# A change to a kernel

A Trainium2 kernel in raw Bass. Each change is traced through the code before it is run; then its result is given, and at the end why.

## The inputs

From the reference program:

~~~python
kernel_name = 'mk_gnn_preln_d4_gnn_r32_5a6da7'
~~~

The reference program's inputs, by name, type and shape:

~~~text
x: float32 [50000, 128]
src: int32 [25000]
dst: int32 [25000]
edge_attr_4: float32 [25000, 4]
L0_gnn_a_i: float32 [128]
L0_gnn_a_j: float32 [128]
L0_gnn_W: float32 [128, 128]
L1_gnn_agg_W: float32 [128, 128]
L1_gnn_agg_b: float32 [128]
L1_gnn_edge_W1: float32 [4, 128]
L1_gnn_edge_b1: float32 [128]
L1_gnn_edge_W2: float32 [128, 1]
L1_gnn_edge_b2: float32 [1]
L1_gnn_upd_W1: float32 [256, 128]
L1_gnn_upd_b1: float32 [128]
L1_gnn_upd_W2: float32 [128, 128]
L1_gnn_upd_b2: float32 [128]
L1_gnn_ln_g: float32 [128]
L1_gnn_ln_b: float32 [128]
L1_gnn_res_W: float32 [128, 128]
L2_gnn_W: float32 [128, 128]
L3_gnn_eps: float32 [1]
L3_gnn_W1: float32 [128, 256]
L3_gnn_b1: float32 [256]
L3_gnn_W2: float32 [256, 128]
L3_gnn_b2: float32 [128]
~~~

## The kernel

This version passes the check below. Parts that the changes do not touch are left out, as marked.

~~~python
from contextlib import ExitStack, contextmanager
import concourse.bass as bass
from concourse import mybir
F32 = mybir.dt.float32
BF16 = mybir.dt.bfloat16
I32 = mybir.dt.int32
ALU = mybir.AluOpType
ACT = mybir.ActivationFunctionType
N = 50000
E = 25000
D = 128
P = 128
ET = -(-E // P)
EP = ET * P
K = 4
EG = ET // K
GC = P * K
PN = P
GN = PN * K
NG = -(-N // GN)
NPAD = NG * GN
# ... lines 22 to 27 left out
DUMP = W * K * P
# ... lines 29 to 32 left out
DW = D + 4
def ds(start, size):
    return bass.ds(start, size)
class Steps:
    def __init__(self, eng, sem, base, passed, between=()):
        self.eng, self.sem, self.value, self.passed, self.between = eng, sem, base, passed, list(between)
# ... lines 39 to 50 left out
    def __init__(self, t_, name, n, rows=P):
# ... lines 52 to 57 left out
def roots(dve, step, s, last, lo, hi):
    step(last)
    dve.sem_inc(step.passed, 1)
# ... lines 61 to 73 left out
def over(eng, n, unroll, ahead, body):
    loops = (n - ahead) // unroll
    for g in range(unroll):
        body(g, g, 0)
    with eng.Fori(1, loops) as i:
        for b in range(unroll):
            body(unroll * i + b, b, i)
    for g in range(unroll * loops, n):
        body(g, g % unroll, g // unroll)
def wait(eng, s, value):
    if not isinstance(value, int) or value > 0:
        eng.wait_ge(s, value)
def there(g, n):
    return not isinstance(g, int) or 0 <= g < n
def program(nc, a, out):
    with ExitStack() as whole:
        bank = [whole.enter_context(nc.psum_tensor(f"bank{i}", [128, 512], F32)) for i in range(8)]
        def sb(name, shape, dt=F32, ctx=whole):
            return ctx.enter_context(nc.sbuf_tensor(name, shape, dt))
        def dram(name, rows, width=D):
            return nc.dram_tensor(name, (rows, width), F32, kind="Internal").ap()
        agg0 = dram("agg0", N + DUMP + 1)
        agg1 = dram("agg1", NPAD, DW)
# ... lines 97 to 109 stand in the diff
                prepare(nc, a, sem, sb, bank, ident, src_t, end_t)
                m_dst = esb("m_dst", [P, ET * D])
                si = esb("si", [P, ET])
                sj = esb("sj", [P, ET])
                alpha = esb("alpha", [P, ET])
                src_p = esb("src_p", [P, ET], I32)
                dst_p = esb("dst_p", [P, ET], I32)
                src_k = esb("src_k", [P, ET], I32)
# ... lines 118 to 124 stand in the diff
                scatter_by_source(nc, a, sem, sb, bank, ident, agg0, m_dst, alpha, src_k, later, spare, ew_t, share, wrow)
# ... lines 126 to 134 stand in the diff
    with ExitStack() as ctx:
        known, kept = {}, {}
        def sem(name, pool=False):
            mine = kept if pool else known
            if name not in mine:
                mine[name] = (whole if pool else ctx).enter_context(nc.semaphore(name))
            return mine[name]
# ... lines 142 to 163 left out
class Runs:
# ... lines 165 to 168 left out
        self.row = {n: t_("row_" + n, [1, 128]) for n in
                    ("k0", "kl", "cont", "on", "g_on", "g_cont", "onb", "g_onb", "g_contb", "edge", "run", "enter")}
        self.rows_s, self.cols_s, self.bank, self.jobs, self.served = sem("s_rows"), sem("s_cols"), bank, [], 0
    def to_row(self, dve, step, dst_row, col):
        step(dve.tensor_copy(self.cols[:, :], col))
        dve.sem_inc(self.rows_s, 1)
# ... lines 175 to 177 left out
    def to_col(self, dve, step):
        dve.sem_inc(self.rows_s, 1)
# ... lines 180 to 183 left out
        key, same, gate, gate_b, row = self.key, self.same, self.gate, self.gate_b, self.row
# ... lines 185 to 205 left out
        row, r = self.row, {n: x_[0:1, 0:P] for n, x_ in self.row.items()}
# ... lines 207 to 214 left out
        row, r = self.row, {n: x_[0:1, 0:P] for n, x_ in self.row.items()}
# ... lines 216 to 224 left out
        row, f, r = self.row, self.f, {n: x_[0:1, 0:P] for n, x_ in self.row.items()}
# ... lines 226 to 234 left out
    def serve(self, pe, ident):
        for n in range(self.served, len(self.jobs)):
            pe.wait_ge(self.rows_s, n + 1)
            if self.jobs[n] == "row":
                pe.transpose(self.bank[6][0:1, 0:P], self.cols[:, 0:1], ident[0:P, 0:P]).then_inc(self.cols_s, 1)
            else:
                pe.transpose(self.bank[7][0:P, 0:1], self.row["enter"][0:1, 0:P], ident[0:1, 0:1]).then_inc(self.cols_s, 1)
        self.served = len(self.jobs)
def prepare(nc, a, sem, sb, bank, ident, src_t, end_t):
    with ExitStack() as ctx:
        loaded, made, step_s = sem("p_loaded"), sem("p_made"), sem("p_step")
        dst_i, nxt_i = sb("dst_i", [P, ET], I32, ctx), sb("nxt_i", [P, ET], I32, ctx)
        key, nxt, isend, tmp = (sb(n, [P, ET], F32, ctx) for n in ("key", "nxt", "isend", "tmp"))
        with nc.Block() as block:
            @block.sync
            def _(sp):
                sp.dma_start(dst_i[:, :], a["dst_t"]).then_inc(loaded, 16)
                sp.dma_start(nxt_i[:, :], a["nxt_t"]).then_inc(loaded, 16)
                sp.dma_start(src_t[:, :], a["src_t"]).then_inc(loaded, 16)
            @block.gpsimd
            def _(pool):
                pool.memset(ident[:, :], 0.0).then_inc(made, 1)
                pool.wait_ge(made, 1)
                pool.affine_select(out=ident[:, :], in_=ident[:, :], compare_op=ALU.not_equal, fill=1.0,
                                   base=0, pattern=[[-1, 128]], channel_multiplier=1).then_inc(made, 1)
            @block.vector
            def _(dve):
                step = Steps(dve, step_s, 0, None)
                dve.wait_ge(loaded, 48)
                dve.tensor_copy(key[:, :], dst_i[:, :])
                step(dve.tensor_copy(nxt[:, :], nxt_i[:, :]))
# ... lines 266 to 272 stand in the diff
        R = 4
        xg = [t_(f"xg{b}", [P, 2 * K, D]) for b in range(R)]
# ... lines 275 to 277 left out
        cur = [t_(f"cur{b}", [P, 2 * K], I32) for b in range(R)]
# ... lines 279 to 283 left out
        w1 = t_("w1", [4, D])
# ... lines 285 to 290 stand in the diff
        gathered = [sem(f"a_gathered{b}", pool=True) for b in range(R)]
        attr = [sem(f"a_attr{b}") for b in range(2)]
        made_w, turned, evac, prod, kept = (sem("a_" + s) for s in ("made_w", "turned", "evac", "prod", "kept"))
        stashed = [sem(f"a_stashed{b}") for b in range(R)]
# ... lines 295 to 301 stand in the diff
            @block.sync
            def _(sp):
                row = lambda n: a[n].rearrange("(o d) -> o d", o=1)
                sp.dma_start(src_p[:, :], a["src"].rearrange("(p t) -> p t", t=ET)).then_inc(consts, 16)
                sp.dma_start(dst_p[:, :], a["dst"].rearrange("(p t) -> p t", t=ET)).then_inc(consts, 16)
                sp.dma_start(src_k[:, :], a["src_k"].rearrange("(p t) -> p t", t=ET)).then_inc(consts, 16)
                sp.dma_start(dst_k[:, :], a["dst_k"].rearrange("(p t) -> p t", t=ET)).then_inc(consts, 16)
# ... lines 309 to 311 left out
                sp.dma_start(b1[:, :], a["L1_gnn_edge_b1"].rearrange("(d o) -> d o", o=1)).then_inc(consts, 16)
# ... lines 313 to 318 stand in the diff
                    sp.dma_start(agg0[NPAD + r * REST:NPAD + (r + n) * REST, :].rearrange("(p r) d -> p (r d)", r=n), zeros[0:REST, 0:n * D]).then_inc(filled, 16)
                def stash(j, b, i):
                    sp.wait_ge(gathered[b], 128 * (i + 1))
                    sp.dma_start(xs.rearrange("(p t) d -> p t d", t=ET)[:, ds(j * K, K), :], xg[b][:, K:2 * K, :]).then_inc(stashed[b], 16)
# ... lines 323 to 338 stand in the diff
            def _(pool):
                pool.memset(zeros[:, :], 0.0).then_inc(zeroed, 1)
                pool.wait_ge(consts, 176)
                def gather(j, b, i):
                    wait(pool, relued, 2 * K * (j - R + 1))
                    pool.sem_inc(passed, 1)
                    wait(pool, stashed[b], 16 * i)
                    pool.sem_inc(passed, 1)
                    pool.wait_ge(staged, 2 * j + 2)
                    pool.sem_inc(passed, 1)
                    for k in range(2 * K):
                        pool.indirect_dma_start(
                            out=xg[b][:, k, :], out_offset=None, in_=a["x"][:, :],
                            in_offset=bass.IndirectOffsetOnAxis(ap=cur[b][:, k:k + 1], axis=0)).then_inc(gathered[b], 16)
                over(pool, EG, R, 1, gather)
            @block.vector
            def _(dve):
# ... lines 356 to 363 left out
                def stage(j, b):
                    dve.tensor_copy(cur[b][:, 0:K], dst_p[:, ds(j * K, K)]).then_inc(staged, 1)
                    dve.tensor_copy(cur[b][:, K:2 * K], src_p[:, ds(j * K, K)]).then_inc(staged, 1)
                def scores(j, b, i, between=()):
                    c = b % 2
                    step = Steps(dve, step_s, j * STATS, passed, between)
                    dve.wait_ge(gathered[b], 128 * (i + 1))
# ... lines 371 to 377 left out
                def group(j, b, i):
# ... lines 379 to 387 left out
                    dve.tensor_copy(si[:, ds(j * K, K)], sc[c][:, 0:K])
                    dve.tensor_copy(sj[:, ds(j * K, K)], sc[c][:, K:2 * K]).then_inc(copied, 1)
                for b in range(R):
                    stage(b, b)
                dve.tensor_tensor(wi[:, :], w0[:, :], ident[:, :], ALU.add).then_inc(made_w, 1)
                step = Steps(dve, runs_s, 0, None)
# ... lines 394 to 399 stand in the diff
                over(dve, EG, R, R + 2, group)
            @block.scalar
            def _(act):
                act.wait_ge(consts, 176)
                def relu(j, b, i):
# ... lines 405 to 408 left out
                    for k in range(2 * K):
                        act.activation(hs[c][:, k, :], xg[b][:, k, :], ACT.Relu, bias=ln[c].nmr[:, k:k + 1],
# ... lines 411 to 415 left out
                    act.activation(ht[c][:, :], bank[3][:, 0:GC], ACT.Copy).then_inc(evac, 1)
                    if there(j - 1, EG):
                        keep(j - 1, 1 - c)
                def keep(j, c):
                    act.wait_ge(prod, j + 1)
                    act.activation(m_dst[:, ds(j * K * D, K * D)], bank[4 + c][0:P, 0:K * D], ACT.Copy).then_inc(kept, 1)
# ... lines 422 to 490 left out
def scatter_by_source(nc, a, sem, sb, bank, ident, agg0, m_dst, alpha, src_p, later, spare, ew_t, share, wrow):
    with ExitStack() as ctx:
        t_ = lambda name, shape, dt=F32: sb("b_" + name, shape, dt, ctx)
        R, T = 3, 4
# ... lines 495 to 504 left out
        step_s, first, msgs, summed, totals, indices = (
            sem("b_" + s) for s in ("step", "first", "msgs", "summed", "totals", "indices"))
# ... lines 507 to 511 left out
        passed = sem("passed")
# ... lines 513 to 646 left out
def layer1_edges(nc, a, sem, sb, bank, ident, agg0, xs, x1, agg1, wrow, src_t, end_t, gates):
    with ExitStack() as ctx:
        t_ = lambda name, shape, dt=F32: sb("e_" + name, shape, dt, ctx)
        R, S, B = 6, 3, 4
        ring, two, three = range(R), range(2), range(S)
        w, wa, bias = t_("w", [D, D]), t_("wa", [D, D]), t_("bias", [D, 1])
        from_i = [t_(f"from_i{b}", [P, K], I32) for b in ring]
# ... lines 654 to 656 left out
        ga, xr = ([t_(f"{n}{b}", [P, K, D]) for b in ring] for n in ("ga", "xr"))
# ... lines 658 to 661 left out
        res = [t_(f"res{b}", [P, K, DW]) for b in three]
        mark = t_("mark", [P, EG, K])
        gathered = [sem(f"e_gathered{b}", pool=True) for b in ring]
        written = [sem(f"e_written{b}", pool=True) for b in three]
        rows_in, nodes_in, nodes_out = ([sem(f"e_{n}{b}") for b in ring] for n in ("rows_in", "nodes_in", "nodes_out"))
        keys_in, weights_in = ([sem(f"e_{n}{b}") for b in two] for n in ("keys_in", "weights_in"))
        consts, from_set, to_set, gated, gelued, added, step_s, stats, relued, turned, evac, prod, silued, weighed, scanned, back, results = (
# ... lines 669 to 672 left out
        passed = sem("passed")
        flat = lambda t: t[:, :, :].rearrange("p k d -> p (k d)")
        gelu_bank = lambda b, n: bank[(4, 5, 7)[(2 * b + n) % 3]]
        half = lambda t, n: t[:, n * K:(n + 1) * K, :].rearrange("p k d -> p (k d)")
        NR = 2 * GN
        rows8 = lambda ap, j: ap[ds(j * NR, NR), :].rearrange("(p k) d -> p k d", k=2 * K)
        real = (N - (EG - 1) * NR) // (2 * K)
        assert EG * NR == NPAD and real * 2 * K == N - (EG - 1) * NR
        with nc.Block(no_gpsimd_drain=True) as block:
            @block.sync
            def _(sp):
# ... lines 684 to 689 left out
                def load_rows(j, b):
                    wait(sp, relued, j - R + 1)
                    sp.dma_start(xr[b][:, :, :], xs[ds(j * GC, GC), :].rearrange("(k p) d -> p k d", p=P)).then_inc(rows_in[b], 16)
# ... lines 693 to 727 left out
            def _(pool):
                def gather(j, b):
# ... lines 730 to 733 left out
                    for k in range(K):
                        pool.indirect_dma_start(
                            out=ga[b][:, k, :], out_offset=None, in_=agg0[0:N, :],
                            in_offset=bass.IndirectOffsetOnAxis(ap=from_i[b][:, k:k + 1], axis=0)).then_inc(gathered[b], 16)
# ... lines 738 to 765 left out
            def _(dve):
# ... lines 767 to 775 left out
                def add(j, b, i):
# ... lines 777 to 881 left out
            def _(pe):
# ... lines 883 to 892 left out
                def turn_back(j, b):
                    pe.wait_ge(scanned, j + 1)
                    wait(pe, results, j - 1)
# ... lines 896 to 909 left out
                over(pe, EG, R, 2, group)
# ... lines 911 to 922 left out
    dve.tensor_copy(split[64:65, :], part[64:65, :]).then_inc(made, 1)
# ... lines 924 to 930 stand in the diff
        NQ, NR, K2 = NG // 2, 2 * GN, 2 * K
# ... lines 932 to 935 left out
        b2, part = t_("b2", [65, D]), t_("part", [65, D])
# ... lines 937 to 942 stand in the diff
        ht = [t_(f"ht{b}", [D, GN]) for b in range(O)]
        early = [Stats(t_, f"early{b}", K2) for b in range(3)]
        ln = [Stats(t_, f"ln{b}", 2 * K2) for b in two]
        loaded = [sem(f"d_loaded{b}") for b in ring]
        stored = [sem(f"d_stored{b}") for b in range(Z)]
# ... lines 948 to 954 stand in the diff
        rows8 = lambda ap, q: ap[ds(q * NR, NR), :].rearrange("(p k) d -> p k d", k=K2)
        def halves(eng, ahead, body):
            def both(q, b, i):
                for n in two:
                    body(2 * q + n, q, b, n, i)
            over(eng, NQ, R, ahead, both)
        with nc.Block(no_gpsimd_drain=True) as block:
            @block.sync
            def _(sp):
                def load(q, b):
                    sp.dma_start(x[b][:, :, :], rows8(x1, q)).then_inc(loaded[b], 16)
                    sp.dma_start(ag[b][:, :, :], rows8(agg1, q)).then_inc(loaded[b], 16)
                def move(q, b, i):
                    sp.wait_ge(sums, 2 * (q + 1))
                    sp.sem_inc(passed, 1)
                    sp.wait_ge(marked, q + 1)
# ... lines 971 to 976 stand in the diff
                sp.dma_start(b2[:, :], row("L1_gnn_upd_b2", 65)).then_inc(b2_in, 16)
# ... lines 978 to 980 left out
                sp.dma_start(wr[:, :], a["L1_gnn_res_W"]).then_inc(consts, 16)
# ... lines 982 to 1004 stand in the diff
                    for k in range(0, K2, 2):
                        last = moments(dve, s, k, x[b][:, k:k + 2, :])
                    return last
                def finish(q, b, i):
# ... lines 1009 to 1012 left out
                    wait(dve, stored[b % Z], 16 * (2 * i + b // Z))
                    for n in two:
                        dve.tensor_tensor(half(z[b % Z], n), half(x[b], n), shift[:, :, :], ALU.add).then_inc(shifted, 1)
                    for n in two:
                        dve.wait_ge(scaled, 2 * q + n + 1)
                        dve.wait_ge(shifted, 2 * q + n + 1)
                        zn = half(z[b % Z], n)
                        dve.tensor_tensor(zn, zn, yn[(2 * b + n) % O][:, :, :], ALU.add).then_inc(sums, 1)
                def group(q, b, i):
                    s, lo = ln[b % 2], (0 if there(q + 3, NQ) else K2)
                    wait(dve, normed, 2 * q + 4 if there(q + 1, NQ) else 2 * NQ)
                    wait(dve, onormed, 2 * q - 2)
                    if there(q + 3, NQ):
                        dve.wait_ge(loaded[(b + 3) % R], 32 * (i + (b + 3) // R + 1))
# ... lines 1027 to 1037 left out
                for b in range(3):
                    dve.wait_ge(loaded[b], 32)
# ... lines 1040 to 1051 left out
            def _(act):
# ... lines 1053 to 1060 left out
                def evacuate(g, b, n):
                    act.wait_ge(turned, g + 1)
                    wait(act, mo, g - O + 1)
                    act.activation(ht[(2 * b + n) % O][:, :], bank[n][:, 0:GN], ACT.Copy).then_inc(evac, 1)
# ... lines 1065 to 1068 left out
                def out_normalize(g, q, b, n):
# ... lines 1070 to 1072 left out
                    for k in range(K):
                        m = K2 + n * K + k
# ... lines 1075 to 1080 stand in the diff
                        evacuate(g + 1, (b + (n + 1) // 2) % R, (n + 1) % 2)
                    if there(g + 2, NG):
# ... lines 1083 to 1088 stand in the diff
                evacuate(0, 0, 0)
                halves(act, 1, body)
# ... lines 1091 to 1096 stand in the diff
                    pe.wait_ge(normed, g + 1)
                    wait(pe, evac, g - 1)
                    for k in range(K):
                        last = pe.transpose(bank[n][:, k * P:(k + 1) * P], h[n][:, k, :], ident[:, :])
                    last.then_inc(turned, 1)
                def hidden(g, b, n):
# ... lines 1103 to 1105 left out
                    for k in range(K):
                        last = pe.matmul(bank[2 + n][:, k * P:(k + 1) * P], ag[b][:, n * K + k, 0:D], ident[:, :],
# ... lines 1108 to 1132 left out
class Node3:
# ... lines 1134 to 1147 left out
    def make(self, dve, scale_w1):
        step = Steps(dve, self.made_s, 0, None)
        dve.wait_ge(self.consts, self.N_CONSTS)
        step(dve.tensor_scalar(self.eps1[:, :], self.eps1[:, :], 1.0, None, ALU.add))
# ... lines 1152 to 1157 left out
    def outer(self, pe, o, ut, vt):
        for k in range(K):
            pe.matmul(o[0:P, k * D:(k + 1) * D], ut[:, k * P:(k + 1) * P], self.w2[:, 0, :], start=False, stop=False)
        for k in range(K):
# ... lines 1162 to 1178 stand in the diff
        run = [t_(f"run{b}", [D, GC]) for b in two]
        res = [t_(f"res{b}", [P, K, DW]) for b in three]
        nh = [t_(f"nh{b}", [P, 2 * K, D]) for b in two]
# ... lines 1182 to 1187 stand in the diff
            sem("m_" + n) for n in ("w_in", "from_set", "cleared", "step", "stats", "relued", "turned",
                                    "scanned", "back", "results"))
        nrelued, nturned, nevac, nmm, nrelu2, nout, nsums = (
            sem("m_" + n) for n in ("nrelued", "nturned", "nevac", "nmm", "nrelu2", "nout", "nsums"))
        passed = sem("passed")
        flat = lambda ap: ap.rearrange("p k d -> p (k d)")
        half = lambda tile, n: tile[:, n * K:(n + 1) * K, 0:D]
        NR = 2 * GN
        rows8 = lambda ap, j: ap[ds(j * NR, NR), :].rearrange("(p k) d -> p k d", k=2 * K)
        real = (N - (EG - 1) * NR) // (2 * K)
        full = real // 16 * 16
        assert EG * NR == NPAD and real * 2 * K == N - (EG - 1) * NR and 0 < full < real
        with nc.Block(no_gpsimd_drain=True) as block:
            @block.sync
# ... lines 1202 to 1207 stand in the diff
                def store(j, b):
                    sp.wait_ge(nsums, 2 * (j + 1))
                    if isinstance(j, int) and j == EG - 1:
                        for lo, hi in ((0, full), (full, real)):
                            sp.dma_start(out[j * NR + lo * 2 * K:j * NR + hi * 2 * K, :].rearrange("(p k) d -> p k d", k=2 * K),
                                         z[b % S][lo:hi, :, :]).then_inc(stored[b % S], 16)
                    else:
                        sp.dma_start(rows8(out, j), z[b % S][:, :, :]).then_inc(stored[b % S], 16)
                def move(j, b, i):
                    if there(j - 1, EG):
                        store(j - 1, (b - 1) % R)
# ... lines 1219 to 1230 stand in the diff
                for b in three:
                    sp.wait_ge(stored[b], 16 * (len(range(b, EG, S)) + (b == (EG - 1) % S)))
                    sp.wait_ge(kept[b], 16 * len(range(b, EG, S)))
            @block.gpsimd
            def _(pool):
                def gather(j, b):
                    wait(pool, results, j - R + 1)
# ... lines 1238 to 1244 stand in the diff
                def group(j, b, i):
                    if there(j + B, EG):
# ... lines 1247 to 1249 left out
                for b in three:
                    pool.memset(res[b][:, :, D:DW], 0.0).then_inc(cleared, 1)
                over(pool, EG, R, R, group)
# ... lines 1253 to 1259 stand in the diff
                    wait(dve, relued, j - 1)
                    wait(dve, nrelued, 2 * (j - 1))
# ... lines 1262 to 1268 stand in the diff
                    step(roots(dve, step, s, last, 0, 3 * K))
                    minus_mean_over_root(dve, s, 0, 3 * K).then_inc(stats, 1)
                    step.rest()
                def add_nodes(j, b, i, n):
                    wait(dve, stored[b % S], 16 * (2 * i + b // S))
                    dve.wait_ge(nout, 2 * j + n + 1)
                    dve.scalar_tensor_tensor(half(z[b % S], n), bank[6 + n][0:P, 0:K * D].rearrange("p (k d) -> p k d", k=K), 0.0,
# ... lines 1276 to 1283 stand in the diff
                    wait(dve, scanned, j)
                    before = run[(b - 1) % 2][:, GC - 1:GC] if there(j - 1, EG) else 0.0
                    dve.tensor_tensor_scan(run[b % 2][:, :], gates[:, ds(j * GC, GC)], bank[b % 2][:, 0:GC], before,
                                           ALU.mult, ALU.add).then_inc(scanned, 1)
                def group(j, b, i):
# ... lines 1289 to 1299 left out
                    if there(j - 1, EG):
                        add_rows(j - 1, b_, i_)
# ... lines 1302 to 1308 stand in the diff
                dve.tensor_copy(src_f[:, :], src_t[:, :])
                statistics(0, 0, 0, [])
                statistics(1, 1, 0, [])
                dve.wait_ge(cleared, S)
                over(dve, EG, R, B, group)
                last = EG - 1
                step = Steps(dve, step_s, EG * STATS, passed)
                step(dve.scalar_tensor_tensor(none[:, :], marks[:, :], 0.0, src_f[:, :], ALU.is_equal, ALU.mult))
                dve.tensor_tensor(where_t[:, :], none[:, :], marks[:, :], ALU.add)
# ... lines 1318 to 1321 left out
            def _(act):
# ... lines 1323 to 1336 left out
                def node_evacuate(j, n):
                    act.wait_ge(nturned, 2 * j + n + 1)
                    wait(act, nmm, 2 * (j - 1) + n + 1)
                    act.activation(nt[n][:, :], bank[3][:, 0:GC], ACT.Copy).then_inc(nevac, 1)
# ... lines 1341 to 1363 left out
            def _(pe):
# ... lines 1365 to 1380 left out
                def turn(j, b):
                    pe.wait_ge(relued, j + 1)
                    wait(pe, scanned, j - 1)
                    for k in range(K):
                        last = pe.transpose(bank[b % 2][:, k * P:(k + 1) * P], h[b % 2][:, k, :], ident[:, :])
                    last.then_inc(turned, 1)
                def sums_times_w(j, b):
                    pe.wait_ge(scanned, j + 1)
                    wait(pe, results, j)
# ... lines 1390 to 1392 left out
                def group(j, b, i):
# ... lines 1394 to 1400 left out
                        turn_nodes(j + 1, (b + 1) % R, 0)
# ... lines 1402 to 1408 stand in the diff
                outer(EG - 1, 1)
                sums_times_w(EG - 1, (EG - 1) % R)
def layer3(nc, a, sem, sb, bank, ident, table, xe, share, out, where_t, end_t, gates):
    with ExitStack() as ctx:
        t_ = lambda name, shape, dt=F32: sb("n_" + name, shape, dt, ctx)
        R, S, B = 6, 3, 4
        HT = ET // 2
        two, three = range(2), range(S)
        n3 = Node3(t_, sem, "n_")
        share_r, share_t = t_("share_r", [HT, 2, P]), t_("share_t", [P, ET])
        from_i = [t_(f"from_i{b}", [P, K], I32) for b in range(R)]
        to_i = [t_(f"to_i{b}", [P, K], I32) for b in three]
        xg = [t_(f"xg{b}", [P, K, DW]) for b in range(R)]
        xd = [t_(f"xd{b}", [P, K, DW]) for b in range(R)]
# ... lines 1423 to 1425 left out
        res = [t_(f"res{b}", [P, K, D]) for b in three]
        gathered = [sem(f"n_gathered{b}", pool=True) for b in range(R)]
        written = [sem(f"n_written{b}", pool=True) for b in three]
        rows_in = [sem(f"n_rows_in{b}") for b in range(R)]
        share_in, share_turned, share_set, from_set, to_set, step_s, stats, relued, turned, scanned, rst, mm, relu2, mo, results = (
            sem("n_" + n) for n in ("share_in", "share_turned", "share_set", "from_set", "to_set", "step", "stats", "relued", "turned",
                                    "scanned", "rst", "mm", "relu2", "mo", "results"))
        passed = sem("passed")
        flat = lambda ap: ap.rearrange("p k d -> p (k d)")
        N_STATS = STATS + 1
        with nc.Block(no_gpsimd_drain=True) as block:
            @block.sync
            def _(sp):
                def load_rows(j, b):
                    wait(sp, results, j - R + 1)
                    sp.dma_start(xd[b][:, :, :], xe[ds(j * GC, GC), :].rearrange("(p k) d -> p k d", k=K)).then_inc(rows_in[b], 16)
# ... lines 1442 to 1444 left out
                sp.dma_start(share_r[:, :, :], share.rearrange("(h q p) -> q h p", h=2, p=P)).then_inc(share_in, 16)
# ... lines 1446 to 1450 left out
            def _(pool):
                def gather(j, b):
                    wait(pool, relued, j - R + 1)
                    pool.sem_inc(passed, 1)
                    pool.wait_ge(from_set, j + 1)
                    pool.sem_inc(passed, 1)
                    for k in range(K):
                        pool.indirect_dma_start(
                            out=xg[b][:, k, :], out_offset=None, in_=table[:, :],
                            in_offset=bass.IndirectOffsetOnAxis(ap=from_i[b][:, k:k + 1], axis=0)).then_inc(gathered[b], 16)
# ... lines 1461 to 1545 left out
            def _(act):
                def relu(j, b):
# ... lines 1548 to 1550 left out
                    for k in range(2 * K):
                        rows = xg[b][:, k, 0:D] if k < K else xd[b][:, k - K, 0:D]
# ... lines 1553 to 1567 left out
            def _(pe):
# ... lines 1569 to 1579 left out
                def outer(j, b):
                    wait(pe, results, j - 1)
# ... lines 1582 to 1598 left out
                over(pe, EG, R, 1, group)
_INS = ['x', 'src', 'dst', 'L0_gnn_a_i', 'L0_gnn_a_j', 'L0_gnn_W', 'L1_gnn_agg_W', 'L1_gnn_agg_b', 'L1_gnn_edge_W1',
# ... lines 1601 to 1603 left out
def kernel(**inputs):
    import numpy as _np
# ... lines 1606 to 1609 left out
    laid = {name: _np.ascontiguousarray(inputs[name]) for name in _INS}
    pad = lambda v, c: _np.concatenate([v, _np.full((EP - E,) + v.shape[1:], c, v.dtype)])
    laid['src_k'], laid['dst_k'] = pad(laid['src'], NOWHERE), pad(laid['dst'], NOWHERE)
    laid['src'], laid['dst'] = pad(laid['src'], 0), pad(laid['dst'], 0)
# ... lines 1614 to 1621 stand in the diff
    laid['w2t'] = _np.ascontiguousarray(_np.asarray(inputs['L2_gnn_W']).T)
    arrays, aps = {}, {}
    for name, v in laid.items():
        arrays[f"in_{name}"] = v
        aps[name] = nc.dram_tensor(f"in_{name}", v.shape, _mybir.dt.from_np(v.dtype), kind="ExternalInput").ap()
    out = nc.dram_tensor("out_x", (N, D), F32, kind="ExternalOutput").ap()
    program(nc, aps, out)
    r = _run(nc, [arrays], core_ids=[0])
    return r.results[0]["out_x"]
~~~

## The check

Each version is built for the chip and then run in the instruction-level simulator with its race detector on. The run must end, and the outputs must be finite and agree with the reference within bounds. A version can fail by a data race, a semaphore race, a deadlock, NaN or inf, wrong values, a read of memory that it has not written, or a refusal by the build. The simulator fills memory that was never written with NaN and refuses most reads of bytes that still belong to an earlier tile. The race detector takes semaphore waits and drains, with what follows from them, as order. Queue order serves between TensorE's matmuls and transposes, except in the row-tile case below; on another engine it does not order a compute instruction's write after an earlier compute instruction's read, whatever the distance. It also counts as data races, when nothing orders them, two engines on one PSUM bank and 32-partition quadrant, reads included; two matmuls from different row tiles of one tiling mode into one bank and quadrant; and two Pool instructions in which different Q7 cores both read or both write the same 16 partitions, the cores being counted from each operand's start partition. A wait on an engine's compute instruction covers its earlier compute instructions. Most reads of SBUF or PSUM bytes last written under another tensor's name are refused, padding included.

## Change 1, to the kernel above

~~~diff
--- before.py
+++ after.py
@@ -97,13 +97,15 @@
         x1 = dram("x1", NPAD)
         table = dram("table", NPAD + EP, DW)
         x2, xe = table[0:NPAD, :], table[NPAD:NPAD + EP, :]
-        xs = dram("xs", EP)
+        xs, xd = dram("xs", EP), dram("xd", EP)
+        need = nc.dram_tensor("need", (EG,), I32, kind="Internal").ap()
         share = nc.dram_tensor("share", (EP,), F32, kind="Internal").ap()
         wrow = nc.dram_tensor("wrow", (EP,), F32, kind="Internal").ap()
         ident = sb("ident", [128, 128])
         src_t = sb("src_t", [P, ET], I32)
         end_t = sb("end_t", [P, ET], I32)
         where_t = sb("where_t", [P, ET], I32)
+        need_t = sb("need_t", [1, EG], I32)
         with semaphores(nc, whole) as sem:
             with ExitStack() as ctx:
                 esb = lambda name, shape, dt=F32: sb(name, shape, dt, ctx)
@@ -118,7 +120,7 @@
                 dst_k = esb("dst_k", [P, ET], I32)
                 ew_t = esb("ew_t", [P, ET])
                 runs = Runs(lambda n, shape: esb("s_" + n, shape), sem, bank)
-                edge_rows(nc, a, sem, sb, bank, ident, agg0, agg1, xs, m_dst, si, sj, src_p, dst_p, src_k, dst_k, ew_t, runs, share)
+                edge_rows(nc, a, sem, sb, bank, ident, agg0, agg1, xs, m_dst, si, sj, src_p, dst_p, src_k, dst_k, ew_t, runs, share, need, need_t, table)
                 later = esb("later", [P, 3, P])
                 spare = esb("spare_rows", [P, ET])
                 softmax(nc, sem, sb, bank, ident, si, sj, runs, alpha, later, spare)
@@ -126,9 +128,9 @@
         gates = sb("gates", [P, EP], BF16)
         with semaphores(nc, whole) as sem:
             layer1_edges(nc, a, sem, sb, bank, ident, agg0, xs, x1, agg1, wrow, src_t, end_t, gates)
-            layer1_nodes(nc, a, sem, sb, bank, ident, x1, agg1, x2)
+            layer1_nodes(nc, a, sem, sb, bank, ident, x1, agg1, x2, xd, need_t)
         with semaphores(nc, whole, last=True) as sem:
-            layer2(nc, a, sem, sb, bank, ident, x2, xe, out, src_t, where_t, gates)
+            layer2(nc, a, sem, sb, bank, ident, x2, xd, xe, out, src_t, where_t, gates)
             layer3(nc, a, sem, sb, bank, ident, table, xe, share, out, where_t, end_t, gates)
 @contextmanager
 def semaphores(nc, whole, last=False):
@@ -266,7 +268,7 @@
                 step(dve.tensor_tensor(isend[:, :], key[:, :], nxt[:, :], ALU.not_equal))
                 step(dve.scalar_tensor_tensor(tmp[:, :], key[:, :], float(SKIP), isend[:, :], ALU.subtract, ALU.mult))
                 step(dve.tensor_scalar(end_t[:, :], tmp[:, :], float(SKIP), None, ALU.add))
-def edge_rows(nc, a, sem, sb, bank, ident, agg0, agg1, xs, m_dst, si, sj, src_p, dst_p, src_k, dst_k, ew_t, runs, share):
+def edge_rows(nc, a, sem, sb, bank, ident, agg0, agg1, xs, m_dst, si, sj, src_p, dst_p, src_k, dst_k, ew_t, runs, share, need, need_t, table):
     with ExitStack() as ctx:
         t_ = lambda name, shape, dt=F32: sb("a_" + name, shape, dt, ctx)
         zeros = t_("zeros", [PN, FILL * DW])
@@ -285,6 +287,8 @@
         b1 = t_("b1", [D, 1])
         w2 = t_("w2", [D, 1])
         b2 = t_("b2", [P, 1])
+        top_i, top_f, top = t_("top_i", [EG, GC], I32), t_("top_f", [EG, GC]), t_("top", [EG, 1])
+        need_i = t_("need_i", [EG, 1], I32)
         at = [t_(f"at{b}", [4, GC]) for b in range(2)]
         hid = [t_(f"hid{b}", [D, GC]) for b in range(2)]
         consts, zeroed, filled = sem("a_consts"), sem("a_zeroed"), sem("a_filled")
@@ -295,7 +299,7 @@
         staged, stats, relued, dots, copied, step_s, hid_mm, hid_done, ew_mm = (
             sem("a_" + s) for s in ("staged", "stats", "relued", "dots", "copied", "step", "hid_mm", "hid_done", "ew_mm"))
         passed = sem("passed")
-        counted, counted_out, runs_s = (sem("a_" + n) for n in ("counted", "counted_out", "runs_s"))
+        counted, counted_out, needs_in, runs_s, tops_in = (sem("a_" + n) for n in ("counted", "counted_out", "needs_in", "runs_s", "tops_in"))
         REST = 80
         assert EG * FILL * P == NPAD and (N + DUMP - NPAD) % REST == 0
         with nc.Block() as block:
@@ -313,6 +317,7 @@
                 sp.dma_start(w2[:, :], a["L1_gnn_edge_W2"]).then_inc(consts, 16)
                 sp.dma_start(b2[:, :], row("L1_gnn_edge_b2").broadcast_to([P, 1])).then_inc(consts, 16)
                 sp.dma_start(w0[:, :], a["L0_gnn_W"]).then_inc(consts, 16)
+                sp.dma_start(top_i[:, :], a["dst"].rearrange("(g e) -> g e", e=GC)).then_inc(tops_in, 16)
                 sp.wait_ge(zeroed, 1)
                 for r in range(0, (N + DUMP - NPAD) // REST, FILL):
                     n = min(FILL, (N + DUMP - NPAD) // REST - r)
@@ -323,16 +328,20 @@
                 def supply(j, b, i):
                     wait(sp, hid_mm, j - 1)
                     sp.dma_start(at[b % 2][:, :], a["attr"][:, ds(j * GC, GC)]).then_inc(attr[b % 2], 16)
-                    for agg, width in ((agg0, D), (agg1, DW)):
+                    for agg, width in ((agg0, D), (agg1, DW), (table, DW)):
                         sp.dma_start(agg[ds(j * P * FILL, P * FILL), :].rearrange("(p r) d -> p (r d)", r=FILL), zeros[:, 0:FILL * width]).then_inc(filled, 16)
                     if there(j - 1, EG):
                         stash(j - 1, (b - 1) % R, i if b else i - 1)
+                    if isinstance(j, int) and j == R - 1:
+                        sp.wait_ge(counted, 1)
+                        sp.dma_start(share.rearrange("(p t) -> p t", t=ET), runs.f[:, :]).then_inc(counted_out, 16)
+                        sp.dma_start(need.rearrange("(g o) -> g o", o=1), need_i[:, :]).then_inc(counted_out, 16)
                 over(sp, EG, R, 1, supply)
                 stash(EG - 1, (EG - 1) % R, (EG - 1) // R)
-                sp.wait_ge(counted, 1)
-                sp.dma_start(share.rearrange("(p t) -> p t", t=ET), runs.f[:, :]).then_inc(counted_out, 16)
-                sp.wait_ge(counted_out, 16)
-                sp.wait_ge(filled, (2 * EG + 3) * 16)
+                sp.wait_ge(counted_out, 32)
+                sp.dma_start(need_t[:, :], need.rearrange("(o g) -> o g", o=1)).then_inc(needs_in, 16)
+                sp.wait_ge(needs_in, 16)
+                sp.wait_ge(filled, (3 * EG + 3) * 16)
                 for b in range(R):
                     sp.wait_ge(stashed[b], 16 * len(range(b, EG, R)))
             @block.gpsimd
@@ -394,6 +403,12 @@
                 runs.links(dve, step, dst_k)
                 step(dve.memset(runs.w[:, :], 1.0))
                 runs.one_over_total(dve, step, runs.w)
+                dve.wait_ge(tops_in, 16)
+                step(dve.tensor_copy(top_f[:, :], top_i[:, :]))
+                step(dve.tensor_reduce(top[:, :], top_f[:, :], mybir.AxisListType.X, ALU.max))
+                step(dve.tensor_copy(need_i[:, :], top[:, :]))
+                step(dve.tensor_scalar(need_i[:, :], need_i[:, :], 10, None, ALU.logical_shift_right))
+                step(dve.tensor_scalar(need_i[:, :], need_i[:, :], 1, None, ALU.add))
                 dve.sem_inc(counted, 1)
                 scores(0, 0, 0)
                 scores(1, 1, 0)
@@ -924,7 +939,7 @@
 def put_bias(pe, o, ones, split, rows=P):
     pe.matmul(o[0:rows, 0:K * D].rearrange("p (k d) -> p k d", k=K), ones[:, :],
               split[:, :].rearrange("p (o d) -> p o d", o=1).broadcast_to([65, K, D]), start=True, stop=False)
-def layer1_nodes(nc, a, sem, sb, bank, ident, x1, agg1, x2):
+def layer1_nodes(nc, a, sem, sb, bank, ident, x1, agg1, x2, xd, need_t):
     with ExitStack() as ctx:
         t_ = lambda name, shape, dt=F32: sb("d_" + name, shape, dt, ctx)
         R, Z, O = 8, 4, 4
@@ -937,6 +952,9 @@
         b2s, ones = t_("b2s", [65, D], BF16), t_("ones", [65, P], BF16)
         x, ag = ([t_(f"{n}{b}", [P, K2, width]) for b in ring] for n, width in (("x", D), ("ag", DW)))
         z = [t_(f"z{b}", [P, K2, DW]) for b in range(Z)]
+        dst_i = t_("dst_i", [P, ET], I32)
+        V = 4
+        rows = [t_(f"rows{v}", [P, K, DW]) for v in range(V)]
         yn = [t_(f"yn{b}", [P, K, D]) for b in range(O)]
         h = [t_(f"h{b}", [P, K, D]) for b in two]
         ut = [t_(f"ut{b}", [D, GN]) for b in two]
@@ -948,7 +966,8 @@
         consts, b2_in, gains_in, made, made_s, first_s, step_s, normed, turned, evac, mm, silued, mo, stats, onormed, scaled, shifted, sums = (
             sem("d_" + s) for s in ("consts", "b2_in", "gains_in", "made", "made_s", "first_s", "step_s", "normed", "turned", "evac",
                                     "mm", "silued", "mo", "stats", "onormed", "scaled", "shifted", "sums"))
-        cleared, marked = sem("d_cleared"), sem("d_marked")
+        cleared, marked, done, dst_in = sem("d_cleared"), sem("d_marked"), sem("d_done"), sem("d_dst_in")
+        fetched, handed = ([sem(f"d_{n}{v}", pool=True) for v in range(V)] for n in ("fetched", "handed"))
         passed = sem("passed")
         flat = lambda ap: ap.rearrange("p k d -> p (k d)")
         half = lambda tile, n: tile[:, n * K:(n + 1) * K, 0:D]
@@ -971,6 +990,11 @@
                     sp.dma_start(rows8(x2, q), z[b % Z][:, :, :]).then_inc(stored[b % Z], 16)
                     if there(q + R, NQ):
                         load(q + R, b)
+                    if there(q - 2, NQ):
+                        landed((b - 2) % R, i if b >= 2 else i - 1)
+                def landed(b, i):
+                    sp.wait_ge(stored[b % Z], 16 * (2 * i + b // Z + 1))
+                    sp.sem_inc(done, 1)
                 row = lambda n, to: a[n].rearrange("(o d) -> o d", o=1).broadcast_to([to, D])
                 for b in range(3):
                     load(b, b)
@@ -982,23 +1006,37 @@
                 for k in range(K):
                     sp.dma_start(gain[:, k, :], row("L1_gnn_ln_g", P)).then_inc(gains_in, 16)
                     sp.dma_start(shift[:, k, :], row("L1_gnn_ln_b", P)).then_inc(gains_in, 16)
+                sp.dma_start(dst_i[:, :], a["dst0_t"]).then_inc(dst_in, 16)
                 for b in range(3, R):
                     load(b, b)
                 over(sp, NQ, R, R, move)
-                for b in range(Z):
-                    sp.wait_ge(stored[b], 16 * len(range(b, NQ, Z)))
+                for q in (NQ - 2, NQ - 1):
+                    landed(q % R, q // R)
             @block.gpsimd
             def _(pool):
-                def mark(q, b, i):
-                    pool.wait_ge(loaded[b], 32 * (i + 1))
-                    pool.sem_inc(passed, 1)
-                    wait(pool, stored[b % Z], 16 * (2 * i + b // Z))
-                    pool.sem_inc(passed, 1)
-                    pool.tensor_copy(z[b % Z][:, :, D:D + 1], ag[b][:, :, D:D + 1]).then_inc(marked, 1)
                 for b in range(Z):
                     pool.memset(z[b][:, :, D:DW], 0.0).then_inc(cleared, 1)
-                pool.wait_ge(cleared, Z)
-                over(pool, NQ, R, R, mark)
+                pool.wait_ge(dst_in, 16)
+                def hand_on(j):
+                    pool.wait_ge(fetched[j % V], 64 * (j // V + 1))
+                    pool.sem_inc(passed, 1)
+                    pool.dma_start(xd[j * GC:(j + 1) * GC, :].rearrange("(k p) d -> p k d", p=P), rows[j % V][:, :, 0:D]).then_inc(handed[j % V], 16)
+                for j in range(EG):
+                    pool.wait_ge(done, pool.value_load(need_t[0:1, j:j + 1], min_val=1, max_val=NQ))
+                    pool.sem_inc(passed, 1)
+                    if j >= V:
+                        pool.wait_ge(handed[j % V], 16 * (j // V))
+                        pool.sem_inc(passed, 1)
+                    for k in range(K):
+                        pool.indirect_dma_start(
+                            out=rows[j % V][:, k, :], out_offset=None, in_=x2[0:N, :],
+                            in_offset=bass.IndirectOffsetOnAxis(ap=dst_i[:, j * K + k:j * K + k + 1], axis=0)).then_inc(fetched[j % V], 16)
+                    if j >= 2:
+                        hand_on(j - 2)
+                for j in (EG - 2, EG - 1):
+                    hand_on(j)
+                for v in range(V):
+                    pool.wait_ge(handed[v], 16 * len(range(v, EG, V)))
             @block.vector
             def _(dve):
                 def x_moments(s, b):
@@ -1075,6 +1113,10 @@
                         last = act.activation(yn[o][:, k, :], bank[4 + o][0:P, k * D:(k + 1) * D], ACT.Identity,
                                               bias=s.nmr[:, m:m + 1], scale=s.rstd[:, m:m + 1])
                     last.then_inc(onormed, 1)
+                def mark(q, b, i):
+                    act.wait_ge(loaded[b], 32 * (i + 1))
+                    wait(act, stored[b % Z], 16 * (2 * i + b // Z))
+                    act.activation(z[b % Z][:, :, D:D + 1], ag[b][:, :, D:D + 1], ACT.Copy).then_inc(marked, 1)
                 def body(g, q, b, n, i):
                     silu(g, n)
                     if there(g + 1, NG):
@@ -1083,6 +1125,9 @@
                         normalize(g + 2, q + 1, (b + 1) % R, n)
                     if there(g - 4, NG):
                         out_normalize(g - 4, q - 2, (b - 2) % R, n)
+                        if n == 0:
+                            mark(q - 2, (b - 2) % R, i if b >= 2 else i - 1)
+                act.wait_ge(cleared, Z)
                 for n in two:
                     normalize(n, 0, 0, n)
                 act.wait_ge(consts, 16 * 4)
@@ -1091,6 +1136,7 @@
                 for q in (NQ - 2, NQ - 1):
                     for n in two:
                         out_normalize(2 * q + n, q, q % R, n)
+                    mark(q, q % R, q // R)
             @block.tensor
             def _(pe):
                 def turn(g, b, n):
@@ -1162,17 +1208,17 @@
             last = pe.matmul(o[0:P, k * D:(k + 1) * D], vt[:, k * P:(k + 1) * P], self.w2[:, 1, :],
                              start=False, stop=(k == K - 1))
         return last
-def layer2(nc, a, sem, sb, bank, ident, x2, xe, out, src_t, where_t, gates):
+def layer2(nc, a, sem, sb, bank, ident, x2, xd, xe, out, src_t, where_t, gates):
     with ExitStack() as ctx:
         t_ = lambda name, shape, dt=F32: sb("m_" + name, shape, dt, ctx)
         R, S, B = 6, 3, 4
         two, three = range(2), range(S)
         n3 = Node3(t_, sem, "m_")
         w = t_("w", [D, D])
-        pairs = t_("pairs", [P, EG * 2 * K], I32)
-        from_i = [t_(f"from_i{b}", [P, 2 * K], I32) for b in range(R)]
+        from_i = [t_(f"from_i{b}", [P, K], I32) for b in range(R)]
         marks, none, src_f = (t_(n, [P, ET]) for n in ("marks", "none", "src_f"))
-        xg = [t_(f"xg{b}", [P, 2 * K, DW]) for b in range(R)]
+        xg = [t_(f"xg{b}", [P, K, DW]) for b in range(R)]
+        xr = [t_(f"xr{b}", [P, K, D]) for b in range(R)]
         nx = [t_(f"nx{b}", [P, 2 * K, DW]) for b in range(R)]
         ln = [Stats(t_, f"ln{b}", 3 * K) for b in two]
         h = [t_(f"h{b}", [P, K, D]) for b in two]
@@ -1182,6 +1228,7 @@
         nt, ut, vt = ([t_(f"{n}{b}", [D, GC]) for b in two] for n in ("nt", "ut", "vt"))
         z = [t_(f"z{b}", [P, 2 * K, D]) for b in three]
         gathered = [sem(f"m_gathered{b}", pool=True) for b in range(R)]
+        rows_in = [sem(f"m_rows_in{b}") for b in range(R)]
         nodes_in = [sem(f"m_nodes_in{b}") for b in range(R)]
         kept, stored = ([sem(f"m_{n}{b}") for b in three] for n in ("kept", "stored"))
         w_in, from_set, cleared, step_s, stats, relued, turned, scanned, back, results = (
@@ -1202,6 +1249,8 @@
             def _(sp):
                 def load_nodes(j, b):
                     sp.dma_start(nx[b][:, :, :], rows8(x2, j)).then_inc(nodes_in[b], 16)
+                def load_rows(j, b):
+                    sp.dma_start(xr[b][:, :, :], xd[ds(j * GC, GC), :].rearrange("(k p) d -> p k d", p=P)).then_inc(rows_in[b], 16)
                 def keep(j, b):
                     sp.wait_ge(results, j + 1)
                     sp.dma_start(xe[ds(j * GC, GC), :].rearrange("(p k) d -> p k d", k=K), res[b % S][:, :, :]).then_inc(kept[b % S], 16)
@@ -1219,12 +1268,14 @@
                         keep(j - 1, (b - 1) % R)
                         if there(j - 1 + R, EG):
                             load_nodes(j - 1 + R, (b - 1) % R)
-                sp.dma_start(pairs[:, :], a["pair_t"]).then_inc(w_in, 16)
+                            load_rows(j - 1 + R, (b - 1) % R)
                 sp.dma_start(w[:, :], a["w2t"]).then_inc(w_in, 16)
                 for b in range(R):
                     load_nodes(b, b)
                     if b == 1:
                         n3.load(sp, a)
+                for b in range(R):
+                    load_rows(b, b)
                 over(sp, EG, R, R, move)
                 store(EG - 1, (EG - 1) % R)
                 keep(EG - 1, (EG - 1) % R)
@@ -1238,7 +1289,7 @@
                     pool.sem_inc(passed, 1)
                     pool.wait_ge(from_set, j + 1)
                     pool.sem_inc(passed, 1)
-                    for k in range(2 * K):
+                    for k in range(K):
                         pool.indirect_dma_start(
                             out=xg[b][:, k, :], out_offset=None, in_=x2[0:N, :],
                             in_offset=bass.IndirectOffsetOnAxis(ap=from_i[b][:, k:k + 1], axis=0)).then_inc(gathered[b], 16)
@@ -1253,7 +1304,7 @@
             @block.vector
             def _(dve):
                 def set_from(j, b):
-                    dve.tensor_copy(from_i[b][:, :], pairs[:, ds(j * 2 * K, 2 * K)]).then_inc(from_set, 1)
+                    dve.tensor_copy(from_i[b][:, :], src_t[:, ds(j * K, K)]).then_inc(from_set, 1)
                 def statistics(j, b, i, between):
                     s = ln[b % 2]
                     step = Steps(dve, step_s, j * STATS, passed, between)
@@ -1262,7 +1313,7 @@
                     dve.wait_ge(nodes_in[b], 16 * (i + 1))
                     for k in range(0, 2 * K, 2):
                         moments(dve, s, K + k, nx[b][:, k:k + 2, 0:D])
-                    dve.wait_ge(gathered[b], 128 * (i + 1))
+                    dve.wait_ge(gathered[b], 64 * (i + 1))
                     dve.tensor_copy(marks[:, ds(j * K, K)].rearrange("p (k o) -> p k o", o=1), xg[b][:, 0:K, D:D + 1])
                     for k in range(0, K, 2):
                         last = moments(dve, s, k, xg[b][:, k:k + 2, 0:D])
@@ -1276,8 +1327,9 @@
                                              half(nx[b], n), ALU.max, ALU.add).then_inc(nsums, 1)
                 def add_rows(j, b, i):
                     wait(dve, kept[b % S], 16 * (2 * i + b // S))
+                    dve.wait_ge(rows_in[b], 16 * (i + 1))
                     dve.wait_ge(back, j + 1)
-                    dve.tensor_tensor(res[b % S][:, :, 0:D], bank[2][0:P, 0:K * D].rearrange("p (k d) -> p k d", k=K), half(xg[b], 1), ALU.add).then_inc(results, 1)
+                    dve.tensor_tensor(res[b % S][:, :, 0:D], bank[2][0:P, 0:K * D].rearrange("p (k d) -> p k d", k=K), xr[b][:, :, :], ALU.add).then_inc(results, 1)
                 def scan(j, b):
                     dve.wait_ge(turned, j + 1)
                     wait(dve, back, j - 1)
@@ -1302,7 +1354,6 @@
                     scan(j, b)
                     if there(j - 1, EG):
                         add_nodes(j - 1, b_, i_, 1)
-                dve.wait_ge(w_in, 32)
                 for b in range(B):
                     set_from(b, b)
                 n3.make(dve, True)
@@ -1402,7 +1453,7 @@
                     if there(j - 1, EG):
                         sums_times_w(j - 1, (b - 1) % R)
                     outer(j, 0)
-                pe.wait_ge(w_in, 32)
+                pe.wait_ge(w_in, 16)
                 pe.wait_ge(n3.made, 1)
                 turn_nodes(0, 0, 0)
                 over(pe, EG, R, 1, group)
@@ -1614,8 +1665,7 @@
     laid['src_t'] = _np.ascontiguousarray(laid['src'].reshape(ET, P).T)
     laid['dst_t'] = _np.ascontiguousarray(laid['dst_k'].reshape(ET, P).T)
     laid['nxt_t'] = _np.ascontiguousarray(_np.append(laid['dst_k'][1:], _np.int32(-1)).astype(_np.int32).reshape(ET, P).T)
-    both = _np.stack([laid['src'].reshape(EG, K, P), laid['dst'].reshape(EG, K, P)])
-    laid['pair_t'] = _np.ascontiguousarray(both.transpose(3, 1, 0, 2).reshape(P, EG * 2 * K))
+    laid['dst0_t'] = _np.ascontiguousarray(laid['dst'].reshape(ET, P).T)
     laid['dst_row'] = _np.concatenate([_np.full(1, -1, _np.int32), laid['dst_k']]).astype(_np.int32)
     laid['src_p'] = _np.ascontiguousarray(laid['src_k'].reshape(P, ET).T)
     laid['attr'] = _np.ascontiguousarray(pad(_np.asarray(inputs['edge_attr_4']), 0).T)
~~~

### Trace

1. Hunks in order.
 - `program`: new DRAM `xd` (EP rows) and `need` (EG int32), new SBUF `need_t` [1,49], and changed calls.
 - `edge_rows`: tiles `top_i`, `top_f`, `top`, `need_i`; semaphores `needs_in`, `tops_in`; a zero fill of `table` rows 0 to NPAD; `share` and `need` sent at supply j = 3; final waits 32 and (3*EG+3)*16; five DVE steps.
 - `layer1_nodes`: `dst_i`, `rows0..3`; semaphores `done`, `dst_in`, `fetched`, `handed`; SP `landed`; Pool now gathers x2 into `xd`; `mark` moves from Pool to ScalarE.
 - `layer2`: `pairs` goes, `from_i` and `xg` halve, `xr` and `rows_in` come, `w_in` drops to 16.
 - Host: `dst0_t` replaces `pair_t`.

2. Constants. ET = 196, EP = 25088, EG = 49, GC = 512, NG = 98, NPAD = 50176, NQ = 49, NR = 1024, FILL = 8. With these, `need_i` is (max dst in the group >> 10) + 1, at most (49999 >> 10) + 1 = 49 = NQ, and at least 1. That fits `min_val=1, max_val=NQ`. The block that holds row r is r >> 10, since `rows8` takes 1024 rows per q.

3. Arithmetic for `need`. `top_i` is 49 by 512 from the zero-padded `dst`, so no padding index enlarges a maximum. Values stay below 2^24, so fp32 copies and the max are exact. The shift runs on int32 bits; the add of 1 is exact. Each instruction sits in `step(...)`. Does `step` wait after its instruction? In `prepare`, `key` is copied with no step and used right after the next step, so it does. The in-place shift and add are therefore ordered, and `dve.sem_inc(counted, 1)` follows their completion. The positional order of `tensor_reduce` arguments cannot be tested on the printed lines.

4. SP at j = 3 waits `counted`. Can DVE reach it? DVE stages four slots, runs `links` and `one_over_total` with the TensorE's transposes, and waits `tops_in`, whose DMA is issued before `zeroed`. `scores(0,0,0)` comes after. SP has already issued attr 0 to 3 and consts by then, and its own earlier `stash(2)` needs only gathers that the four stages allow. If TensorE did some hidden work earlier, SP's own `wait(sp, hid_mm, 2)` stood there before the change. No cycle shows. The fill count is 98 + 49 + 3 DMAs: three per trip plus the same 3 tail DMAs; (3*EG+3)*16 matches.

5. `need` goes out through DRAM. Both outgoing DMAs are counted by `counted_out` at the full 32 before `need_t` is loaded, and `needs_in` 16 is awaited before the block ends. The Trainium skill's DMA page says only the full count means the data landed; that is what is awaited. Pool's `value_load(need_t...)` is in a later block, so the bytes are there.

6. `landed`. For q = 8i+b it waits `stored[b%4]` at 16*(2i + b//4 + 1) = 16*(q//4 + 1). At q = 10 (b=2, i=1) it takes slot b'=0, i=1: 48, the third store on stored[0], of block 8. The next store on that semaphore is block 12, issued later by SP itself, so nothing else can fill the count. At q = 8 (b=0) the call is `landed(6, 0)`: 32 on stored[2], block 6, right. The tail 47 and 48 give (7,5) and (0,6): 16*12 and 16*13, right. `done` then reaches 49, incremented by SP alone and in block order. So `done >= need` means that blocks 0 to need-1 have all landed.

7. `mark` on ScalarE. Body q, n = 0, calls mark(q-2). At q = 2: loaded[0] >= 32, no stored wait. At q = 9 (b=1, i=1): b'=7, i'=0: loaded[7] >= 32, stored[3] >= 16, block 3's store, which freed slot 3. The tail marks 47 and 48 make 49. `Copy` is one of the fillers that the Trainium skill's ScalarE page puts in every table set. The column D is cleared by Pool; ScalarE waits `cleared` Z first, and SP's store waits `marked`, so padding and mark are both ordered before the store. Reload of `ag[b]` follows `marked`. DVE writes only columns 0 to D through `half`, so the bytes are disjoint.

8. Deadlock on the moved mark? ScalarE at body q waits store(q-6), which needs `sums` 2(q-5) and mark(q-6), made in body q-4. DVE's `finish` for q-6 needs out_normalize of q-6, also in body q-4. Group q waits `onormed` 2q-2, i.e. blocks to q-2, and its `finish` of a block waits the store four blocks earlier. The exact position of `finish` in `group` is left out, but two to three blocks of slack remain. SP's load of q+3 is in move(q-5), needing mark(q-5) from body q-3. No cycle is visible. SP no longer depends on Pool beyond the initial memsets, so Pool's wait on `done` closes nothing.

9. Pool slots. Gather j into rows[j%4] waits handed 16*(j//4): hand_on(j-4) was issued at trip j-2, right. hand_on waits fetched 64*(j//4+1): four DMAs of 16 per use. At j = 48: handed[0] >= 192, twelve sends (0 to 44), right. Final waits: 13 on slot 0 and 12 on the rest. All rows of `xd` are written and landed before layer2.

10. The riskiest access: the indirect read from `x2[0:N, :]` while SP still stores later blocks of x2. If the detector took the whole source range, this would race. The rows actually read lie below need*1024, all landed by step 6. The added zero fill of `table` also means that even a whole-range read meets no unwritten bytes. The whole-range risk remains for the race test only; the per-lane dump rows (`DUMP = W*K*P`) fit a row-wise treatment of indirect scatters, without proving it.

11. Registers: 49 unrolled `value_load` calls on Pool. Each value dies at its wait. How the builder keeps registers is not printed; a residual build risk.

12. Layout in layer2. `dst0_t[p, t]` is dst[t*128+p]; `xd` row j*512 + k*128 + p gets column j*4+k; `xr` reads the same "(k p)" order, matching the old pair layout for dst. `src_t` has the zero-padded src in the same order. Gather count is 4*16 = 64. `xr[b]` is reloaded after `keep(j-1)` waited `results`, after `add_rows` read it; `rows_in` 16*(i+1) precedes the read. `w_in` has one DMA left, and 16 is awaited.

13. Space. layer1_nodes grows by 784 + 4*2112 = 9232 bytes. The visible large tiles (x 32768, ag 33792, z 16896, gates 50176, yn 8192, ht 8192, h, ut, gain and shift near 12 KiB) come to about 165 KB including the small whole-kernel tiles, with these 9232 bytes, weights and similar still to add; the usable size in the Trainium skill's SBUF page is about 208 KiB.

14. Weighing. No visible count, slot or layout fails. The leading doubt is the overlapped gather from x2, closed by `pool.wait_ge(done, pool.value_load(need_t[0:1, j:j+1], ...))` if rows are judged as accessed; second is the register use. The forecast is a pass, with a data race as the main alternative.

Verdict before the run: it passes the check (chance of passing: 66 in 100).

### Result

The version passed the check. It also gave the right result on a Trainium2 chip.

## Why change 1 passed

A near version was refused by the build:

~~~text
AssertionError: indirect_dma_start: the indexed AP [[132, 50000], [1, 128]] (in_ when in_offset is given, out when out_offset is given) must be contiguous. The chip reads each indexed row at base + index * (product of the sizes after the offset axis) and ignores the AP's strides. Index a contiguous view instead, for example flatten the tensor and multiply the indices by the real row stride.
  line 1678, in kernel: program(nc, aps, out)
  line 131, in program: layer1_nodes(nc, a, sem, sb, bank, ident, x1, agg1, x2, xd, need_t)
  line 1015, in layer1_nodes: @block.gpsimd
  line 1031, in _: pool.indirect_dma_start(
~~~

From that version to this one (the hunks that bear on the fault; 2 others are left out):

~~~diff
--- before.py
+++ after.py
@@ -329,5 +329,5 @@
                     wait(sp, hid_mm, j - 1)
                     sp.dma_start(at[b % 2][:, :], a["attr"][:, ds(j * GC, GC)]).then_inc(attr[b % 2], 16)
-                    for agg, width in ((agg0, D), (agg1, DW)):
+                    for agg, width in ((agg0, D), (agg1, DW), (table, DW)):
                         sp.dma_start(agg[ds(j * P * FILL, P * FILL), :].rearrange("(p r) d -> p (r d)", r=FILL), zeros[:, 0:FILL * width]).then_inc(filled, 16)
                     if there(j - 1, EG):
@@ -342,5 +342,5 @@
                 sp.dma_start(need_t[:, :], need.rearrange("(o g) -> o g", o=1)).then_inc(needs_in, 16)
                 sp.wait_ge(needs_in, 16)
-                sp.wait_ge(filled, (2 * EG + 3) * 16)
+                sp.wait_ge(filled, (3 * EG + 3) * 16)
                 for b in range(R):
                     sp.wait_ge(stashed[b], 16 * len(range(b, EG, R)))
@@ -955,5 +955,5 @@
         dst_i = t_("dst_i", [P, ET], I32)
         V = 4
-        rows = [t_(f"rows{v}", [P, K, D]) for v in range(V)]
+        rows = [t_(f"rows{v}", [P, K, DW]) for v in range(V)]
         yn = [t_(f"yn{b}", [P, K, D]) for b in range(O)]
         h = [t_(f"h{b}", [P, K, D]) for b in two]
@@ -1021,5 +1021,5 @@
                     pool.wait_ge(fetched[j % V], 64 * (j // V + 1))
                     pool.sem_inc(passed, 1)
-                    pool.dma_start(xd[j * GC:(j + 1) * GC, :].rearrange("(k p) d -> p k d", p=P), rows[j % V][:, :, :]).then_inc(handed[j % V], 16)
+                    pool.dma_start(xd[j * GC:(j + 1) * GC, :].rearrange("(k p) d -> p k d", p=P), rows[j % V][:, :, 0:D]).then_inc(handed[j % V], 16)
                 for j in range(EG):
                     pool.wait_ge(done, pool.value_load(need_t[0:1, j:j + 1], min_val=1, max_val=NQ))
@@ -1030,5 +1030,5 @@
                     for k in range(K):
                         pool.indirect_dma_start(
-                            out=rows[j % V][:, k, :], out_offset=None, in_=x2[0:N, 0:D],
+                            out=rows[j % V][:, k, :], out_offset=None, in_=x2[0:N, :],
                             in_offset=bass.IndirectOffsetOnAxis(ap=dst_i[:, j * K + k:j * K + k + 1], axis=0)).then_inc(fetched[j % V], 16)
                     if j >= 2:
~~~

The easiest place to break was Pool's new gather of destination rows. It indexes rows of `x2`, which are 132 wide (D + 4). The near version passed `in_=x2[0:N, 0:D]`, an access pattern `[[132, 50000], [1, 128]]`. The message gives the rule: the chip finds a row at base + index * (product of the sizes after the offset axis) and ignores the strides, so it would step 128 elements where rows lie 132 apart. The build refused it.

Here `in_=x2[0:N, :]` is contiguous, so the product is 132. Two lines follow from it: `rows` becomes `[P, K, DW]` to take whole rows, and `rows[j % V][:, :, 0:D]` drops the four extra columns on the way to `xd`.

The gather also overlaps SP's stores of later x2 blocks. `pool.wait_ge(done, pool.value_load(need_t[0:1, j:j + 1], ...))` holds trip j until every block up to the group's largest destination has landed. This version also zero-fills `table` rows 0 to NPAD through `(agg0, D), (agg1, DW), (table, DW)`, counted by `(3 * EG + 3) * 16`.

The trace in hindsight. The forecast was right. Steps 6 and 10 decided it: block-ordered `done` covers each row read. Step 10 quotes `x2[0:N, :]` but never tests that the indexed view is contiguous, the point on which the near version was refused.

Step 8 holds where it says "which needs `sums` 2(q-5) and mark(q-6)". `move(q)` waits `sums` 2 * (q + 1), so the store of q-6 needs 2(q-5) sums, which agrees; ScalarE's wait for it stands in mark(q-2), whose slot was last stored by block q-6, so that also agrees. 

Step 8 rested on the left-out place of `finish`, step 13 on an unfinished sum, step 11 on a guess about registers. The pass settles the register doubt, the space doubt and the race doubt of step 10 for the simulator; the chip run gave the right result.

To carry over. When an indirect DMA is pointed at a table whose rows are wider than the data wanted, check that the indexed view is contiguous and that the receiving tile takes the full row; when it overlaps the table's stores, check that the awaited count covers the highest indexed row.
